# A change to a kernel

A Trainium2 kernel in raw Bass. Each change is traced through the code before it is run; then its result is given, and at the end why.

## The inputs

The reference program's inputs, by name, type and shape:

~~~text
x: float32 [4096, 128]
adj: float32 [4096, 4096]
L0_gnn_W_proj: float32 [128, 128]
L0_gnn_b_proj: float32 [128]
L0_gnn_W_gcn: float32 [128, 128]
L0_gnn_b_gcn: float32 [128]
L0_ffn_Wg: float32 [8, 128]
L0_ffn_bg: float32 [8]
L0_ffn_W1: float32 [8, 512, 128]
L0_ffn_b1: float32 [8, 512]
L0_ffn_W2: float32 [8, 128, 512]
L0_ffn_b2: float32 [8, 128]
~~~

## The kernel

This version passes the check below. Parts that the changes do not touch are left out, as marked.

~~~python
import numpy as np
import concourse.bass as bass
from concourse import mybir
from contextlib import ExitStack
P = 128
IW = 512
CK = 4
WS = 128.0
WX = 16.0
ROW = 130
TS = 256
def gnn_moe_layer(nc, x, adj_tiles, adj_rows, w_proj, b_proj, w_gcn, b_gcn,
                  w_gate, b_gate, w1, b1, w2, b2, out):
    fp32, bf16, fp16, i32 = mybir.dt.float32, mybir.dt.bfloat16, mybir.dt.float16, mybir.dt.int32
    ALU, ACT, AX = mybir.AluOpType, mybir.ActivationFunctionType, mybir.AxisListType
    N, D = x.shape
    C = N // P
    TOPK = 350
    EPS = 1e-5
    E, H = b2.shape[0], w1.shape[2]
    HB = H // P
    NB = N // IW
    NK = C // CK
    NBUF = 4
    R = 4
    SEG = P // R
    STEPS = 15
    SUB = IW // P
    PIECES = [(0, CK), (CK, 3 * CK), (3 * CK, C)]
    XG = 4
    Q = 2 * SUB
    RS = N + TS
    NT = 2 * N // TS + E - 1
    NX = 8
    F0 = 15
    NG = (NT - F0) // NX
    AHEAD = 2
    NTA = NT + AHEAD
    PW = 512
    NPC = E * H // PW
    WAT = [1 + i for i in range(2 * NPC)]
    NCH = NB * NK
    ORDER = list(range(1, NB // 2 + 1)) + [0] + list(range(NB // 2 + 1, NB))
    START = [19, 27, 35, 43, 47, 51, 58, 65]
    AT_ADD, AT_NORM, AT_TURN, AT_COPY, AT_GATE = 1, 2, 3, 3, 4
    AT_CHOOSE, AT_SECOND, AT_EXP, AT_PLACE, AT_PROB, AT_ASSIGN = 4, 5, 5, 6, 6, 6
    LATER = [0] * NB
    OUT = 1
    FIX = NK + OUT + 2
    STEP0 = FIX + 7
    TIE = STEP0 + STEPS
    END = START[-1] + 10
    NOWHERE = 1 << 20
    xs = nc.dram_tensor("routed_rows", (E * RS + TS, ROW), fp32).ap()
    ys = nc.dram_tensor("expert_rows", (2 * N, D), fp32).ap()
    ctx = ExitStack()
    with ctx:
        ctx.enter_context(nc.allow_low_precision(reason="counts of at most 128 are exact"))
        def sb(name, shape, dt=fp32):
            return ctx.enter_context(nc.sbuf_tensor(name, shape, dt))
        def sem(name):
            return ctx.enter_context(nc.semaphore(name))
        xres = sb("xres", [P, C, D])
        g_sb = sb("g_sb", [P, C, D])
        feat_t = sb("feat_t", [P, N])
        w1h, w1l = sb("w1h", [P, E, H], fp16), sb("w1l", [P, E, H], fp16)
        w2h, w2l = sb("w2h", [P, E, HB, D], fp16), sb("w2l", [P, E, HB, D], fp16)
        wstage = sb("wstage", [P, 4, PW])
        abuf = sb("abuf", [P, NBUF, CK, IW])
        tbuf = sb("tbuf", [P, NBUF, CK, IW])
        marks = sb("marks", [P, 2, CK, IW], bf16)
        aug = sb("aug", [P, 2, 2, SUB, ROW])
        xnt = sb("xnt", [P, IW])
        t_flat = tbuf[:, :, :, :].rearrange("p a b c -> p (a b c)")
        xnorm_t = feat_t
        aug_flat = aug[:, :, :, :, :].rearrange("p a b c d -> p (a b c d)")
        h2t = aug_flat[:, 0:2 * IW].rearrange("p (a i) -> p a i", a=2)
        a_flat = abuf[:, :, :, :].rearrange("p a b c -> p (a b c)")
        xld = a_flat[:, 0:NX * 2 * ROW].rearrange("p (n s w) -> p n s w", n=NX, s=2)
        ysb = a_flat[:, 2560:2560 + NX * TS].rearrange("p (n s d) -> p n s d", n=NX, s=2)
        yin = t_flat.rearrange("p (g k c d) -> p g k c d", g=NK, k=2, d=D)
        t_half = t_flat[:, 5632:8192].bitcast(fp16)
        hh = t_half[:, 0:2 * HB * TS].rearrange("p (q h s) -> p q h s", q=2, h=HB)
        hl = t_half[:, 2 * HB * TS:4 * HB * TS].rearrange("p (q h s) -> p q h s", q=2, h=HB)
        xhl = t_half[:, 4 * HB * TS:4 * HB * TS + 4 * TS].rearrange("p (q v s) -> p q v s", q=2, v=2)
        ident = sb("ident", [P, P])
        ident_h = sb("ident_h", [P, P], fp16)
        fold = sb("fold", [P, P])
        nrm = sb("nrm", [P, SUB, D])
        xnorm = [v.rearrange("p (c d) -> p c d", d=D)
                 for v in (nrm[:, :, :].rearrange("p c d -> p (c d)"), xnt[:, :],
                           aug_flat[:, 2 * IW:3 * IW], aug_flat[:, 3 * IW:4 * IW])]
        ones_f = sb("ones_f", [P, P])
        ones_bf = sb("ones_bf", [P, P], bf16)
        before = sb("before", [P, P], bf16)
        same_row = sb("same_row", [P, P], bf16)
        before_row = sb("before_row", [P, P], bf16)
        ones_h = sb("ones_h", [P, P], fp16)
        wp_sb = sb("wp_sb", [P, D])
        wg_sb = sb("wg_sb", [P, D])
# ... lines 101 to 105 left out
        b1_f = sb("b1_f", [E * HB, P])
        b1_h = sb("b1_h", [E * HB, 2, P], fp16)
        b2_f = sb("b2_f", [2, E, D])
        b2_h = sb("b2_h", [2, E, D], fp16)
        b2_hl = sb("b2_hl", [P, E, D], fp16)
        pidx = sb("pidx", [P, 1], i32)
        is_p1 = sb("is_p1", [2, 1])
        is_p0 = sb("is_p0", [2, 1])
        stats = sb("stats", [P, C, 6])
        mean = sb("mean", [P, C])
        var = sb("var", [P, C])
        rstd = sb("rstd", [P, C])
        tmp = sb("tmp", [P, C])
        rowid = sb("rowid", [P, C], i32)
        rowidf = sb("rowidf", [P, C])
# ... lines 121 to 145 left out
        pair = sb("pair", [P, 2], bf16)
        need = sb("need", [P, 1])
        fixrow = sb("fixrow", [P, D])
        fixed = sb("fixed", [P, R])
# ... lines 150 to 180 left out
        bank = [ctx.enter_context(nc.psum_tensor(f"bank{i}", [P, 512], fp32)) for i in range(8)]
# ... lines 182 to 191 left out
        ps_fixt = bank[7][:, 384:384 + P]
        ps_xt = [bank[4 + q][:, 0:TS].bitcast(fp16) for q in range(2)]
        s_x = [sem(f"s_xpiece{i}") for i in range(len(PIECES))]
        s_w = sem("s_w")
# ... lines 196 to 202 left out
        s_b1row = sem("s_b1row")
        s_one = sem("s_one")
        s_const = sem("s_const")
        s_ident = sem("s_ident")
# ... lines 207 to 252 left out
        class RouteSems:
            def __init__(self, v):
                self.r1 = sem("s_r1" + v)
                self.x2 = sem("s_x2" + v)
                self.st = sem("s_st" + v)
                self.ns = sem("s_ns" + v)
                self.xn = sem("s_xn" + v)
                self.r2 = sem("s_r2" + v)
                self.xt = sem("s_xt" + v)
                self.cut = sem("s_cut" + v)
                self.ax = sem("s_ax" + v)
                self.r3 = sem("s_r3" + v)
# ... lines 265 to 270 left out
                self.sl = sem("s_sl" + v)
                self.scat = [sem(f"s_scat{i}" + v) for i in range(2)]
        early, general = RoundSems("_early"), RoundSems("_general")
        routed, rerouted = RouteSems(""), RouteSems("_again")
        fixed_early = sem("s_fixed_early")
        s_padb = sem("s_padb")
        s_padr = sem("s_padr")
# ... lines 278 to 291 left out
        def fetch_rows(eng, f, r):
            eng.wait_ge(f.ids, r + 1)
            eng.sem_inc(s_spare, 1)
            for q in range(R):
                row = eng.value_load(ids[0:1, q:q + 1], min_val=0, max_val=N - 1)
                eng.dma_start(rowval[q * SEG:(q + 1) * SEG, :], adj_rows[bass.ds(row, 1), :]
                              .rearrange("o (s f) -> s (o f)", s=SEG)).then_inc(f.rows, 16)
        def load_experts(nc, eng, t, n):
            return nc.values_load_multi_w_load_instructions(
                tile_ei[0:1, bass.ds(t, n)], engines=[eng.engine], min_val=0, max_val=E - 1,
                skip_runtime_bounds_check_because="tile_ei is min(count, E - 1) of nonnegative counts")[1]
        def read_redo(eng):
            eng.wait_ge(s_redo, 1)
            eng.sem_inc(s_spare, 1)
            return eng.value_load(redo_i[0:1, 0:1], min_val=0, max_val=N)
        def read_rounds(eng):
            eng.wait_ge(s_nr, 1)
            eng.sem_inc(s_spare, 1)
            return eng.value_load(nrounds[0:1, 0:1], min_val=1, max_val=N // R)
        def norm_scale(eng, link, c0, n, fused=True):
            st, mn, vr, rs, tp = (a[:, c0:c0 + n] for a in (stats, mean, var, rstd, tmp))
            eng.tensor_tensor(mn, st[:, :, 1], st[:, :, 4], ALU.add)
            eng.tensor_tensor(vr, st[:, :, 2], st[:, :, 5], ALU.add)
            link(eng.tensor_tensor(tp, st[:, :, 1], st[:, :, 4], ALU.subtract))
            eng.tensor_scalar(mn, mn, 0.5, None, ALU.mult)
            eng.tensor_scalar(vr, vr, 1.0 / D, EPS, ALU.mult, ALU.add)
            if fused:
                link(eng.scalar_tensor_tensor(tp, tp, 0.25, tp, ALU.mult, ALU.mult))
            else:
                link(eng.tensor_tensor(tp, tp, tp, ALU.mult))
                link(eng.tensor_scalar(tp, tp, 0.25, None, ALU.mult))
            link(eng.tensor_tensor(vr, vr, tp, ALU.add))
            link(eng.tensor_scalar(rs.bitcast(i32), vr.bitcast(i32), -0.5, float(0x5F3759DF), ALU.mult, ALU.add))
            link(eng.tensor_scalar(vr, vr, -0.5, None, ALU.mult))
            for step in range(3):
                link(eng.tensor_tensor(tp, rs, rs, ALU.mult))
                link(eng.tensor_tensor(tp, tp, vr, ALU.mult))
                if fused:
                    last = eng.scalar_tensor_tensor(rs, tp, 1.5, rs, ALU.add, ALU.mult)
                else:
                    link(eng.tensor_scalar(tp, tp, 1.5, None, ALU.add))
                    last = eng.tensor_tensor(rs, rs, tp, ALU.mult)
                if step < 2:
                    link(last)
            return last
        block = ctx.enter_context(nc.Block())
        @block.sync
        def _(sp):
            def load_x(i):
                c0, c1 = PIECES[i]
                sp.dma_start(xres[:, c0:c1, :], x[c0 * P:c1 * P, :].rearrange("(c p) d -> p c d", p=P)
                             ).then_inc(s_x[i], 16)
            load_x(0)
            load_x(1)
            for n in range(NCH):
                if n >= NBUF:
                    sp.wait_ge(s_sq, n - NBUF + 1)
                    sp.wait_ge(s_raw, n - NBUF + 1)
                sp.dma_start(abuf[:, n % NBUF, :, :], adj_tiles[n // NK, n % NK, :, :, :]).then_inc(s_a[n % NBUF], 16)
                if n == 0:
                    load_x(2)
            sp.wait_ge(s_padb, 1)
            sp.dma_start(xs[E * RS:E * RS + TS, :].rearrange("(s p) w -> p s w", p=P), pad[:, :, :]
                         ).then_inc(s_pads, 16)
            redo = read_redo(sp)
            with sp.If(redo > 0):
                sp.wait_ge(routed.xn, NB)
                sp.dma_start(xres[:, :, :], x.rearrange("(c p) d -> p c d", p=P)).then_inc(s_xre, 16)
                sp.wait_ge(s_key, 1)
                sp.dma_start(keyrow.rearrange("o (p t) -> o p t", p=P),
# ... lines 362 to 365 left out
                for i in range(2):
                    sp.wait_ge(rerouted.scat[i], NB // 2 * Q * 16)
            sp.wait_ge(s_padr, 1)
            for e in range(E):
                row = sp.value_load(pad_i[0:1, e:e + 1], min_val=0, max_val=E * RS - TS)
                sp.dma_start(xs[bass.ds(row, TS), :].rearrange("(p s) w -> p s w", p=P), pad[:, :, :]
                             ).then_inc(s_pads, 16)
            sp.wait_ge(s_pads, 16 * (E + 1))
            for i in range(2):
                sp.wait_ge(routed.scat[i], NB // 2 * Q * 16)
            sp.wait_ge(s_tab, 1)
            def load_tile(t, u):
                row = sp.value_load(tile_ri[0:1, bass.ds(t, 1)], min_val=0, max_val=E * RS)
                sp.dma_start(xld[:, u, :, :], xs[bass.ds(row, TS), :].rearrange("(p s) w -> p s w", p=P)
                             ).then_inc(s_xl[u], 16)
            for t in range(F0):
# ... lines 382 to 405 left out
        def _(pool):
            links = [0]
            def link(ins):
                links[0] += 1
                ins.then_inc(s_pool, 1)
                pool.wait_ge(s_pool, links[0])
# ... lines 412 to 420 left out
            def load_weights(i):
                if i >= 4:
                    pool.wait_ge(s_split, i - 3)
                pool.dma_start(wstage[:, i % 4, :], w_in[1 - i // NPC][:, i % NPC * PW:(i % NPC + 1) * PW]
                               ).then_inc(s_wst[i % 4], 16)
# ... lines 426 to 434 left out
            link(pool.affine_select(out=fold[:, :], in_=fold[:, :], compare_op=ALU.not_equal, fill=0.0,
                                    base=-2 * (P - 1), pattern=[[1, P]], channel_multiplier=1))
            pool.tensor_copy(ident_h[:, :], ident[:, :]).then_inc(s_one, 1)
            link(pool.memset(ones_h[:, :], WX))
            link(pool.affine_select(out=before[:, :], in_=ones_bf[:, :], compare_op=ALU.is_ge, fill=0.0, base=-1,
# ... lines 440 to 476 left out
            link(pool.tensor_copy(b2_h[:, :, :], b2_f[:, :, :]))
            link(pool.tensor_tensor(b2_f[:, :, :], b2_f[:, :, :], b2_h[:, :, :], ALU.subtract))
            link(pool.tensor_scalar(b2_f[:, :, :], b2_f[:, :, :], is_p1[:, 0:1], 0.0, ALU.mult, ALU.add))
            link(pool.memset(b2_hl[:, :, :], 0.0))
            link(pool.tensor_scalar(b2_hl[0:2, :, :], b2_h[:, :, :], is_p0[:, 0:1], 0.0, ALU.mult, ALU.add))
            pool.tensor_tensor(b2_hl[0:2, :, :], b2_hl[0:2, :, :], b2_f[:, :, :], ALU.add).then_inc(s_const, 1)
            def unit_column():
                pool.wait_ge(s_gp, NK)
                row = aug[:, :, :, :, 0:D].bitcast(fp16)
                pool.memset(row[:, :, :, :, 2 * D - 1:2 * D], 0.0)
                pool.memset(row[:, :, :, :, D - 1:D], 1.0).then_inc(s_one, 1)
            def bias_row():
                pool.wait_ge(s_b1, 2)
                pool.wait_ge(s_split, 2 * NPC)
                for v, dst in enumerate((w1h, w1l)):
                    pool.dma_start(dst[P - 1:P, :, :].rearrange("o e (b p) -> o (e b) p", p=P),
                                   b1_h[:, v, :].rearrange("r (o p) -> r o p", o=1)).then_inc(s_b1row, 16)
            def scatter(i, rs):
                pool.wait_ge(rs.sl, i + 1)
                pool.wait_ge(rs.meta, i + 1)
                pool.wait_ge(rs.ax, i + 1)
                for k in range(2):
                    for cc in range(SUB):
                        pool.indirect_dma_start(
                            xs, bass.IndirectOffsetOnAxis(ap=slots[:, i % 2, k * SUB + cc:k * SUB + cc + 1], axis=0),
                            aug[:, i % 2, k, cc, :], None).then_inc(rs.scat[i % 2], 16)
            unit_column()
            for i in range(8, 2 * NPC):
                load_weights(i)
            bias_row()
            for i, b in enumerate(ORDER):
                if i:
                    scatter(i - 1, routed)
            scatter(NB - 1, routed)
            redo = read_redo(pool)
            with pool.If(redo > 0):
                for b in range(NB):
                    scatter(b, rerouted)
            def store_tile(t, u, loop=True):
                pool.wait_ge(s_yo, t + 1)
                if loop:
                    pool.sem_inc(s_spare, 1)
                for s in range(2):
                    pool.indirect_dma_start(
                        ys, bass.IndirectOffsetOnAxis(ap=xld[:, u, s, D:D + 1].bitcast(i32), axis=0),
                        ysb[:, u, s, :], None, bounds_check=2 * N - 1, oob_is_err=False).then_inc(s_sc[u], 16)
            for t in range(F0):
                store_tile(t, t % NX, loop=False)
            with pool.Fori(0, NG) as g:
                for j in range(NX):
                    store_tile(g * NX + F0 + j, (F0 + j) % NX)
        @block.vector
        def _(dve):
            chain = [s_dve, 0]
            def link(ins):
                chain[1] += 1
                ins.then_inc(chain[0], 1)
                dve.wait_ge(chain[0], chain[1])
            def normal_group(g):
                if g >= XG:
                    dve.wait_ge(s_tr, g - XG + 1)
                for c in range(g * CK, (g + 1) * CK):
                    ins = dve.tensor_scalar(xnorm[g % XG][:, c % CK, :], xres[:, c, :], mean[:, c:c + 1],
                                            rstd[:, c:c + 1], ALU.subtract, ALU.mult)
                ins.then_inc(s_xn1, 1)
            for i, (c0, c1) in enumerate(PIECES):
                dve.wait_ge(s_x[i], 16)
                for c in range(c0, c1):
                    last = dve.bn_stats(stats[:, c, :], xres[:, c, :])
                link(last)
                link(norm_scale(dve, link, c0, c1 - c0))
                for g in range(c0 // CK, c1 // CK):
                    normal_group(g)
            CHAIN = 2 + 3 * STEPS + 1 + 4 + R
            TOTS = STEPS + 1
            links = [0]
            def rlink(f, r, ins):
                links[0] += 1
                ins.then_inc(f.chain, 1)
                dve.wait_ge(f.chain, r * CHAIN + links[0])
            def pick_rows(f, r, row):
                links[0] = 0
                rlink(f, r, dve.max(top[:, :], row))
                dve.tensor_scalar(ids[:, :], top[:, :], -1.0, 0.0, ALU.add, ALU.max).then_inc(f.ids, 1)
                dve.scalar_tensor_tensor(row, row, top[:, R - 1:R], row, ALU.is_lt, ALU.mult)
                rlink(f, r, dve.memset(thr[:, :], 0.0))
            def square_rows(f, r):
                dve.wait_ge(f.rows, (r + 1) * 16 * R)
                dve.scalar_tensor_tensor(rowval[:, :], rowval[:, :], 0.0, rowval[:, :], ALU.max, ALU.mult
                                         ).then_inc(f.rsq, 1)
            def count_candidates(f, r, b):
                rlink(f, r, dve.tensor_tensor(cand[:, :], bits[:, b, :], thr[:, :].bitcast(i32).to_broadcast([P, 4]),
                                              ALU.bitwise_or))
                if b == 0:
                    dve.wait_ge(f.val, r + 1)
                for k in range(1, 4):
                    last = dve.tensor_scalar(rowbf[:, k, :], rowval[:, :], cand[:, k:k + 1].bitcast(fp32), None,
                                             ALU.is_ge, ALU.add, accum_out=ncand[:, k:k + 1])
                last.then_inc(f.part, 1)
            def raise_threshold(f, r, b):
                dve.wait_ge(f.tot, r * TOTS + b + 1)
                rlink(f, r, dve.scalar_tensor_tensor(okc[:, :], ps_ncand, float(TOPK), cand[:, :].bitcast(fp32),
                                                     ALU.is_ge, ALU.mult))
                rlink(f, r, dve.tensor_reduce(thr[:, :], okc[:, :], AX.X, ALU.max))
            def count_ties(f, r):
                dve.tensor_scalar(rowgt[:, :], rowval[:, :], thr[:, 0:1], None, ALU.is_gt, ALU.add,
                                  accum_out=pair[:, 0:1])
                dve.tensor_scalar(roweq[:, :], rowval[:, :], thr[:, 0:1], None, ALU.is_equal, ALU.add,
                                  accum_out=pair[:, 1:2]).then_inc(f.part, 1)
                dve.wait_ge(f.part, (r + 1) * TOTS)
                rlink(f, r, dve.tensor_tensor_scan(rowsc[:, :], ones_f[:, :], roweq[:, :], 0.0, ALU.mult, ALU.add))
            def mask_rows(f, r):
                dve.wait_ge(f.tot, (r + 1) * TOTS)
                rlink(f, r, dve.tensor_scalar(need[:, :], ps_tie[:, 0:1], -1.0, float(TOPK), ALU.mult, ALU.add))
                rlink(f, r, dve.tensor_tensor(need[:, :], need[:, :], ps_tie[:, 1:2], ALU.subtract))
                rlink(f, r, dve.scalar_tensor_tensor(roweq[:, :], rowsc[:, :], need[:, 0:1], roweq[:, :],
                                                     ALU.is_le, ALU.mult))
                rlink(f, r, dve.tensor_tensor(rowgt[:, :], rowgt[:, :], roweq[:, :], ALU.add))
                dve.tensor_tensor(rowgt[:, :], rowgt[:, :], rowval[:, :], ALU.mult).then_inc(f.keep, 1)
            def rows_turned(f, r):
                dve.wait_ge(f.rt, r + 1)
                dve.tensor_copy(row_t[:, :], ps_rowt).then_inc(f.rtc, 1)
            def write_features(f, r):
                dve.wait_ge(f.fix, r + 1)
                dve.sem_inc(s_spare, 1)
                rows = [dve.value_load(ids[0:1, q:q + 1], min_val=0, max_val=N - 1) for q in range(R)]
                for q in range(R):
                    rlink(f, r, dve.tensor_copy(feat_t[:, bass.ds(rows[q], 1)], fixed[:, q:q + 1]))
                assert links[0] == CHAIN, links
            def spread(v):
                return v[:, :].rearrange("p (c o) -> p c o", o=1).to_broadcast([P, SUB, E])
            def first_of_max(src, m, onehot):
                link(dve.tensor_reduce(m[:, :], src, AX.X, ALU.max))
                link(dve.tensor_tensor(hit[:, :, :], src, spread(m), ALU.is_equal))
                link(dve.tensor_tensor(hit[:, :, :], hit[:, :, :], eidx[:, :, :], ALU.mult))
                link(dve.tensor_reduce(pick[:, :], hit[:, :, :], AX.X, ALU.max))
                return dve.tensor_tensor(onehot, eidx[:, :, :], spread(pick), ALU.is_equal)
            def add_features(i, b, rs, scale=False):
                dve.wait_ge(rs.r1, i + 1)
                xb = xres[:, b * SUB:(b + 1) * SUB, :]
                dve.tensor_tensor(xb, xb, ps_x2[:, :].rearrange("p (c d) -> p c d", c=SUB), ALU.add
                                  ).then_inc(rs.x2, 1)
                dve.wait_ge(rs.x2, i + 1)
                for cc in range(SUB):
                    last = dve.bn_stats(stats[:, b * SUB + cc, :], xres[:, b * SUB + cc, :])
                if scale:
                    link(last)
                    last = norm_scale(dve, link, b * SUB, SUB)
                last.then_inc(rs.ns if scale else rs.st, 1)
            def normalise(i, b, rs):
                dve.wait_ge(rs.ns, i + 1)
                if i:
                    dve.wait_ge(rs.r2, i)
                    dve.wait_ge(rs.cut, 2 * i)
                for cc in range(SUB):
                    c = b * SUB + cc
                    last = dve.tensor_scalar(nrm[:, cc, :], xres[:, c, :], mean[:, c:c + 1],
                                             rstd[:, c:c + 1], ALU.subtract, ALU.mult)
                last.then_inc(rs.xn, 1)
            def cut_rows(i, rs):
                q = i % 2
                if i >= 2:
                    dve.wait_ge(rs.scat[q], i // 2 * Q * 16)
                if i == 0:
                    dve.wait_ge(s_one, 2)
                dve.wait_ge(rs.xn, i + 1)
                row = aug[:, q, 0, :, 0:D].bitcast(fp16)
                dve.tensor_copy(row[:, :, 0:D - 1], nrm[:, :, 0:D - 1]).then_inc(rs.cut, 1)
                dve.wait_ge(rs.cut, 2 * i + 1)
                dve.tensor_tensor(row[:, :, D:2 * D - 1], nrm[:, :, 0:D - 1], row[:, :, 0:D - 1], ALU.subtract
                                  ).then_inc(rs.cut, 1)
            def choose(i, b, rs):
                dve.wait_ge(rs.r3, i + 1)
                dve.tensor_tensor(scores[:, :, :], ps_gate.rearrange("p (c e) -> p c e", e=E),
                                  gate_b[:, :].rearrange("p (o e) -> p o e", o=1).to_broadcast([P, SUB, E]), ALU.add
                                  ).then_inc(rs.score, 1)
                dve.wait_ge(rs.score, i + 1)
                if i:
                    dve.wait_ge(rs.r4, i)
                link(first_of_max(scores[:, :, :], m1, oh[:, 0:SUB, :]))
                link(dve.scalar_tensor_tensor(masked[:, :, :], oh[:, 0:SUB, :], -3.0e38, scores[:, :, :],
                                              ALU.mult, ALU.add))
            def choose_second(i, b, rs):
                first_of_max(masked[:, :, :], m2, oh[:, SUB:Q, :]).then_inc(rs.oh, 1)
                dve.tensor_tensor(ex[:, :], m2[:, :], m1[:, :], ALU.subtract).then_inc(rs.df, 1)
            def probabilities(i, b, rs):
                q = i % 2
                for k in range(2):
                    dve.tensor_copy(aug[:, q, k, :, D].bitcast(i32), dest[:, k, b * SUB:(b + 1) * SUB])
                dve.wait_ge(rs.ex, i + 1)
                link(dve.tensor_scalar(p1[:, :], ex[:, :], 1.0, None, ALU.add))
                link(dve.reciprocal(p1[:, :], p1[:, :]))
                link(dve.tensor_scalar(p1[:, :], p1[:, :], 1.0 / (WS * WX), None, ALU.mult))
                dve.tensor_copy(aug[:, q, 0, :, D + 1], p1[:, :])
                dve.tensor_tensor(aug[:, q, 1, :, D + 1], ex[:, :], p1[:, :], ALU.mult).then_inc(rs.meta, 1)
            def assign(i, rs):
                q = i % 2
                dve.wait_ge(rs.r4, i + 1)
                link(dve.tensor_tensor(place[:, :, :], ps_place,
                                       base[:, :].rearrange("p (o e) -> p o e", o=1).to_broadcast([P, Q, E]), ALU.add))
                link(dve.tensor_tensor(place[:, :, :], place[:, :, :], oh[:, :, :], ALU.mult))
                if i >= 2:
                    dve.wait_ge(rs.scat[q], i // 2 * Q * 16)
                dve.tensor_reduce(slots[:, q, :], place[:, :, :], AX.X, ALU.add)
                dve.tensor_tensor(base[:, :], base[:, :], ps_total, ALU.add).then_inc(rs.sl, 1)
                dve.wait_ge(rs.sl, i + 1)
            def counts_out(ib):
                dve.wait_ge(s_pc, ib + 1)
                dve.tensor_copy(count[:, ib * SUB:(ib + 1) * SUB], ps_cnt[ib % 2][:, 0:SUB]).then_inc(s_cnt, 1)
            def mark_positive(n):
                ib, k = n // NK, n % NK
                mark, bits_in = marks[:, ib % 2, :, :], abuf[:, n % NBUF, :, :].bitcast(i32)
# ... lines 689 to 701 left out
            def split_piece(i):
                j = i % NPC
                if i < NPC:
# ... lines 705 to 708 left out
                    dve.wait_ge(s_whi, i + 1)
                    dve.scalar_tensor_tensor(lo, src, WS, hi, ALU.mult, ALU.subtract).then_inc(s_split, 1)
                else:
                    dve.wait_ge(s_fold, j + 1)
                    dve.tensor_copy(w1h[:, j, :], bank[4 + j % 2][:, :]).then_inc(s_whi, 1)
                    dve.wait_ge(s_whi, i + 1)
                    dve.tensor_tensor(w1l[:, j, :], bank[4 + j % 2][:, :], w1h[:, j, :], ALU.subtract
                                      ).then_inc(s_split, 1)
            def split_bias():
                dve.wait_ge(s_b1t, 1)
                link(dve.tensor_scalar(b1_f[:, :], bank[7][0:E * HB, 0:P], WX, None, ALU.mult))
                dve.tensor_copy(b1_h[:, 0, :], b1_f[:, :]).then_inc(s_b1, 1)
                dve.wait_ge(s_b1, 1)
                dve.tensor_tensor(b1_h[:, 1, :], b1_f[:, :], b1_h[:, 0, :], ALU.subtract).then_inc(s_b1, 1)
            for n in range(END):
                if n < NCH:
# ... lines 725 to 730 left out
                if n >= NK and n % NK == OUT + 1:
                    if n // NK <= NB:
                        counts_out(n // NK - 1)
                if n == FIX:
                    dve.wait_ge(s_const, 1)
                    dve.wait_ge(s_cnt, 1)
                    link(dve.tensor_scalar(key0[:, :], count[:, 0:SUB], float(TOPK), None, ALU.is_gt))
                    link(dve.scalar_tensor_tensor(key0[:, :], count[:, 0:SUB], 0.0, key0[:, :], ALU.is_lt, ALU.add))
                    dve.tensor_tensor(key0[:, :], key0[:, :], rowidf[:, 0:SUB], ALU.mult).then_inc(s_key0, 1)
                if n == FIX + 2:
                    dve.wait_ge(s_keyrow0, 16)
                    pick_rows(early, 0, keyrow0[:, :])
                if n == FIX + 5:
                    square_rows(early, 0)
                if STEP0 < n <= TIE:
                    raise_threshold(early, 0, n - STEP0 - 1)
                if STEP0 <= n < TIE:
                    count_candidates(early, 0, n - STEP0)
                if n == TIE:
                    count_ties(early, 0)
                if n == TIE + 1:
                    mask_rows(early, 0)
                if n == TIE + 2:
                    rows_turned(early, 0)
                if n == TIE + 7:
                    write_features(early, 0)
                    dve.memset(tmp[:, :], 0.0).then_inc(fixed_early, 1)
                for i, b in enumerate(ORDER):
                    if n == START[i] + AT_ADD:
                        add_features(i, b, routed, scale=True)
                    if n == START[i] + LATER[i] + AT_NORM:
                        normalise(i, b, routed)
                        cut_rows(i, routed)
                    if n == START[i] + LATER[i] + AT_CHOOSE:
                        choose(i, b, routed)
                    if n == START[i] + LATER[i] + AT_SECOND:
                        choose_second(i, b, routed)
                    if n == START[i] + LATER[i] + AT_PROB:
                        probabilities(i, b, routed)
                    if n == START[i] + LATER[i] + AT_ASSIGN:
                        assign(i, routed)
            dve.wait_ge(s_cnt, NB)
            link(dve.tensor_scalar(flags[:, :], count[:, :], float(TOPK), None, ALU.is_gt))
            link(dve.scalar_tensor_tensor(flags[:, :], count[:, :], 0.0, flags[:, :], ALU.is_lt, ALU.add))
            dve.tensor_reduce(flagged[:, 0:1], flags[:, :], AX.X, ALU.add)
            dve.tensor_reduce(flagged[:, 1:2], flags[:, 0:SUB], AX.X, ALU.add).then_inc(s_flagged, 1)
            dve.wait_ge(s_nflags, 1)
            link(dve.tensor_copy(nflags[:, :], ps_flag[0:1, :]))
            link(dve.tensor_scalar(nflags[:, 1:2], nflags[:, 1:2], float(R), None, ALU.min))
            dve.tensor_tensor(redo_i[:, :], nflags[:, 0:1], nflags[:, 1:2], ALU.subtract).then_inc(s_redo, 1)
            redo = read_redo(dve)
            with dve.If(redo > 0):
                chain[:], before_if = [s_dve2, 0], chain[:]
                for i in range(2):
                    dve.wait_ge(routed.scat[i], NB // 2 * Q * 16)
                link(dve.tensor_copy(base[:, :], base_i[:, :]))
                dve.tensor_tensor(key[:, :], flags[:, :], rowidf[:, :], ALU.mult).then_inc(s_key, 1)
                dve.wait_ge(s_keyrow, 16)
                link(dve.tensor_scalar(keyflag, keyrow, 0.0, None, ALU.is_gt))
                link(dve.tensor_reduce(nflag[:, :], keyflag, AX.X, ALU.add))
                link(dve.tensor_scalar(nflag[:, :], nflag[:, :], 1.0 / R, 0.5 - 0.5 / R, ALU.mult, ALU.add))
                dve.tensor_scalar(nrounds[:, :], nflag[:, :], 1.0, None, ALU.max).then_inc(s_nr, 1)
                rounds = read_rounds(dve)
                with dve.Fori(0, rounds) as r:
                    pick_rows(general, r, keyrow)
                    square_rows(general, r)
                    for b in range(STEPS):
                        count_candidates(general, r, b)
                        raise_threshold(general, r, b)
                    count_ties(general, r)
                    mask_rows(general, r)
                    rows_turned(general, r)
                    write_features(general, r)
                dve.memset(tmp[:, :], 0.0).then_inc(s_fixed, 1)
                dve.wait_ge(s_fixed, 1)
                dve.wait_ge(s_xre, 16)
                for b in range(NB):
                    add_features(b, b, rerouted, scale=True)
                    normalise(b, b, rerouted)
                    cut_rows(b, rerouted)
                    choose(b, b, rerouted)
                    choose_second(b, b, rerouted)
                    probabilities(b, b, rerouted)
                    assign(b, rerouted)
                chain[:] = before_if
            dve.tensor_copy(pad_i[:, :], base[0:1, :]).then_inc(s_padr, 1)
            first = dve.tensor_tensor(tiles[:, :], base[0:1, :], base_i[0:1, :], ALU.subtract)
            link(first)
            link(dve.tensor_scalar(tiles_i[:, :], tiles[:, :], 1.0 / TS, 0.5 - 0.5 / TS, ALU.mult, ALU.add))
            link(dve.tensor_copy(tiles[:, :], tiles_i[:, :]))
            link(dve.tensor_tensor_scan(ends[:, :], ones_f[0:1, 0:E], tiles[:, :], 0.0, ALU.mult, ALU.add))
            link(dve.tensor_scalar(skip[:, :], tiles[:, :], -float(TS), float(RS), ALU.mult, ALU.add))
            TT = [1, NTA, E]
            link(dve.tensor_tensor(past, tnum[:, :, :],
                                   ends[:, :].rearrange("p (o e) -> p o e", o=1).to_broadcast(TT), ALU.is_ge))
            link(dve.tensor_reduce(tile_e[:, :], past, AX.X, ALU.add))
            link(dve.tensor_tensor(jump, past,
                                   skip[:, :].rearrange("p (o e) -> p o e", o=1).to_broadcast(TT), ALU.mult))
            link(dve.tensor_reduce(tile_r[:, :], jump, AX.X, ALU.add))
            link(dve.scalar_tensor_tensor(tile_r[:, :], tnum[:, :, 0], float(TS), tile_r[:, :], ALU.mult, ALU.add))
            dve.tensor_scalar(tile_ei[:, :], tile_e[:, :], float(E - 1), None, ALU.min)
            dve.tensor_scalar(tile_ri[:, :], tile_r[:, :], float(E * RS), None, ALU.min).then_inc(s_tab, 1)
            def copy_x(t, q, fresh=False):
                dve.wait_ge(s_xp, t + 1)
                if not fresh:
                    dve.wait_ge(s_h, (t - 1) * 2)
                dve.tensor_copy(xhl[:, q, :, :].rearrange("p v s -> p (v s)"), ps_xt[q]).then_inc(s_xc, 1)
            def cut_h(t, q):
                for half in range(2):
                    hb = slice(half * 2, half * 2 + 2)
                    dve.wait_ge(s_relu, t * 2 + half + 1)
                    dve.scalar_tensor_tensor(hl[:, q, hb, :].rearrange("p h s -> p (h s)"), bank[2 * q + half][:, :],
                                             0.0, hh[:, q, hb, :].rearrange("p h s -> p (h s)"),
                                             ALU.max, ALU.subtract).then_inc(s_hs, 1)
            copy_x(0, 0, fresh=True)
            copy_x(1, 1, fresh=True)
            for t in range(F0):
                cut_h(t, t % 2)
# ... lines 849 to 853 left out
            for g in range(NK):
                xb = xres[:, g * CK:(g + 1) * CK, :]
                dve.wait_ge(s_yl[g], 16)
                link(dve.tensor_tensor(xb, xb, yin[:, g, 0, :, :], ALU.add))
                dve.tensor_tensor(xb, xb, yin[:, g, 1, :, :], ALU.add).then_inc(s_sum, 1)
        @block.scalar
        def _(act):
# ... lines 861 to 866 left out
            def square_chunk(n):
                act.wait_ge(s_a[n % NBUF], (n // NBUF + 1) * 16)
                if n >= NBUF:
                    act.wait_ge(s_pe, n - NBUF + 1)
                act.activation(tbuf[:, n % NBUF, :, :], abuf[:, n % NBUF, :, :], ACT.Square).then_inc(s_sq, 1)
            def tanh_chunk(n):
                act.wait_ge(s_sq, n + 1)
                act.activation(tbuf[:, n % NBUF, :, :], tbuf[:, n % NBUF, :, :], ACT.Tanh).then_inc(s_t, 1)
            def turned_out(g):
                act.wait_ge(s_tr, g + 1)
                act.activation(xnorm_t[:, g * IW:(g + 1) * IW], [ps_x2, ps_xn][g % 2][:, :], ACT.Copy
                               ).then_inc(s_trc, 1)
            def projected_out(g):
                act.wait_ge(s_proj, g + 1)
                if g >= 2:
                    act.wait_ge(s_gp, g - 1)
                act.activation(h2t[:, g % 2, :], bank[6 + g % 2][:, :], ACT.Tanh, bias=bp_sb[:, 0:1]).then_inc(s_h2, 1)
            def gcn_out(g):
                act.wait_ge(s_gp, g + 1)
                act.activation(g_sb[:, g * CK:(g + 1) * CK, :],
                               ps_feat[1][:, :].rearrange("p (c d) -> p c d", c=CK), ACT.Copy).then_inc(s_g, 1)
# ... lines 888 to 894 left out
            def tanh_rows(f, r):
                act.wait_ge(f.rsq, r + 1)
                act.activation(rowval[:, :], rowval[:, :], ACT.Tanh).then_inc(f.val, 1)
            def features_out(f, r):
                act.wait_ge(f.fmm, r + 1)
                act.activation(fixrow[0:R, :], ps_fixrow, ACT.Copy).then_inc(f.frow, 1)
            def relu_rows(f, r):
                act.wait_ge(f.ft, r + 1)
                act.activation(fixed[:, :], ps_fixt[:, 0:R], ACT.Relu, bias=bg_sb[:, 0:1]).then_inc(f.fix, 1)
            def copy_norm(i, rs):
                q = i % 2
                act.wait_ge(rs.r2, i + 1)
                if i:
                    act.wait_ge(rs.r3, i)
                act.activation(xnt[:, :], ps_xn[:, :], ACT.Copy).then_inc(rs.xt, 1)
                act.wait_ge(rs.cut, 2 * i + 2)
                act.activation(aug[:, q, 1, :, 0:D], aug[:, q, 0, :, 0:D], ACT.Copy).then_inc(rs.ax, 1)
            def exp_diff(i, rs):
                act.wait_ge(rs.df, i + 1)
                act.activation(ex[:, :], ex[:, :], ACT.Exp).then_inc(rs.ex, 1)
            def feat_out(ib):
                act.wait_ge(s_pe, (ib + 1) * NK)
                act.activation(feat_t[:, ib * IW:(ib + 1) * IW], ps_feat[ib % 2][:, :], ACT.Relu,
                               bias=bg_sb[:, 0:1]).then_inc(s_ev, 1)
            for n in range(END):
# ... lines 920 to 931 left out
                if n >= NK and n % NK == (OUT if n < NCH else 0):
                    if n // NK <= NB:
                        feat_out(n // NK - 1)
                if n == FIX:
# ... lines 936 to 944 left out
                if n == TIE + 6:
                    relu_rows(early, 0)
                for i in range(NB):
                    if n == START[i] + LATER[i] + AT_COPY:
                        copy_norm(i, routed)
                    if n == START[i] + LATER[i] + AT_EXP:
                        exp_diff(i, routed)
            redo = read_redo(act)
            with act.If(redo > 0):
                rounds = read_rounds(act)
                with act.Fori(0, rounds) as r:
                    tanh_rows(general, r)
                    features_out(general, r)
                    relu_rows(general, r)
                for b in range(NB):
                    copy_norm(b, rerouted)
                    exp_diff(b, rerouted)
            def relu_h(t, q, fresh=False):
                if not fresh:
                    act.wait_ge(s_y, t - 1)
                for half in range(2):
                    act.wait_ge(s_h, t * 2 + half + 1)
                    act.activation(hh[:, q, half * 2:half * 2 + 2, :].rearrange("p h s -> p (h s)"),
                                   bank[2 * q + half][:, :], ACT.Relu).then_inc(s_relu, 1)
            def y_out(t, u, q):
                act.wait_ge(s_y, t + 1)
                for s in range(2):
                    last = act.activation(ysb[:, u, s, :], bank[6 + q][:, s * D:(s + 1) * D], ACT.Copy,
                                          scale=xld[:, u, s, D + 1:D + 2])
                last.then_inc(s_yo, 1)
            for t in range(F0):
# ... lines 976 to 984 left out
            for g in range(NK):
                act.wait_ge(s_sum, g + 1)
                act.dma_start(out[g * IW:(g + 1) * IW, :].rearrange("(c p) d -> p c d", p=P),
                              xres[:, g * CK:(g + 1) * CK, :]).then_inc(s_out, 16)
        @block.tensor
        def _(pe):
            def transposes(src, dst, done):
                for cc in range(CK):
                    last = pe.transpose(dst[:, cc * P:(cc + 1) * P], src(cc), ident[:, :])
                last.then_inc(done, 1)
            pe.wait_ge(s_ident, 1)
            def turn_group(g):
                pe.wait_ge(s_xn1, g + 1)
                if g >= 2:
                    pe.wait_ge(s_trc, g - 1)
                transposes(lambda cc: xnorm[g % XG][:, cc, :], [ps_x2, ps_xn][g % 2], s_tr)
            def project(g):
                pe.wait_ge(s_trc, g + 1)
                if g >= 2:
                    pe.wait_ge(s_h2, g - 1)
                pe.matmul(bank[6 + g % 2][:, :], wp_sb[:, :], xnorm_t[:, g * IW:(g + 1) * IW],
                          start=True, stop=True).then_inc(s_proj, 1)
            def gcn(g):
                pe.wait_ge(s_h2, g + 1)
                if g:
                    pe.wait_ge(s_g, g)
                for cc in range(CK):
                    last = pe.matmul(ps_feat[1][:, cc * P:(cc + 1) * P], h2t[:, g % 2, cc * P:(cc + 1) * P],
                                     wg_sb[:, :], start=True, stop=True)
                last.then_inc(s_gp, 1)
# ... lines 1015 to 1019 left out
            TOTS = STEPS + 1
            def total_candidates(f, r, b):
                pe.wait_ge(f.part, r * TOTS + b + 1)
                pe.matmul(ps_ncand, same_row[:, :], ncand[:, :], start=True, stop=True).then_inc(f.tot, 1)
            def total_ties(f, r):
                pe.wait_ge(f.part, (r + 1) * TOTS)
                pe.matmul(ps_tie[:, 0:1], same_row[:, :], pair[:, 0:1], start=True, stop=True)
                pe.matmul(ps_tie[:, 1:2], before_row[:, :], pair[:, 1:2], start=True, stop=True
                          ).then_inc(f.tot, 1)
            def turn_rows(f, r):
                pe.wait_ge(f.keep, r + 1)
                pe.transpose(ps_rowt, rowgt[:, :], ident[:, :]).then_inc(f.rt, 1)
            def row_features(f, r, cs=range(C)):
                pe.wait_ge(f.rtc, r + 1)
                for c in cs:
                    last = pe.matmul(ps_fixrow, row_t[:, c::SEG], g_sb[:, c, :], start=(c == 0), stop=(c == C - 1))
                if cs[-1] == C - 1:
                    last.then_inc(f.fmm, 1)
            def turn_features(f, r):
                pe.wait_ge(f.frow, r + 1)
                pe.transpose(ps_fixt, fixrow[:, :], ident[:, :]).then_inc(f.ft, 1)
            def features_back(i, b, rs):
                if i:
                    pe.wait_ge(rs.x2, i)
                transposes(lambda cc: feat_t[:, (b * SUB + cc) * P:(b * SUB + cc + 1) * P], ps_x2, rs.r1)
            def normal_transpose(i, rs):
                pe.wait_ge(rs.xn, i + 1)
                if i:
                    pe.wait_ge(rs.xt, i)
                transposes(lambda cc: nrm[:, cc, :], ps_xn, rs.r2)
            def gate(i, rs):
                pe.wait_ge(rs.xt, i + 1)
                if i:
                    pe.wait_ge(rs.sl, i)
                for cc in range(SUB):
                    dst = ps_gate[:, cc * E:(cc + 1) * E]
                    last = pe.matmul(dst, xnt[:, cc * P:(cc + 1) * P], gate_w[:, :], start=True, stop=True)
                last.then_inc(rs.r3, 1)
            def places(i, rs):
                pe.wait_ge(rs.oh, i + 1)
                pe.matmul(ps_place, before[:, :], oh[:, :, :], start=True, stop=False, skip_group_check=True)
                for j in range(Q - 1):
                    n = Q - 1 - j
                    pe.matmul(ps_place[:, j + 1:, :], ones_bf[:, :],
                              oh[:, j:j + 1, :].to_broadcast([P, n, E]), start=False, stop=(j == Q - 2),
                              skip_group_check=True)
                for j in range(Q):
                    last = pe.matmul(ps_total, ones_bf[:, :], oh[:, j, :], start=(j == 0), stop=(j == Q - 1))
                last.then_inc(rs.r4, 1)
            def chunk_features(n):
                ib, k, buf = n // NK, n % NK, n % NBUF
                if k == 0 and ib >= 2:
                    pe.wait_ge(s_ev, ib - 1)
                if ib == 0:
                    pe.wait_ge(s_g, k + 1)
                pe.wait_ge(s_t, n + 1)
                for cc in range(CK):
                    c = k * CK + cc
                    last = pe.matmul(ps_feat[ib % 2][:, :], g_sb[:, c, :], tbuf[:, buf, cc, :],
                                     start=(c == 0), stop=(c == C - 1))
                last.then_inc(s_pe, 1)
            def block_counts(ib):
                if ib >= 2:
                    pe.wait_ge(s_cnt, ib - 1)
                if ib == 0:
                    pe.wait_ge(s_const, 1)
                pe.wait_ge(s_ind, 2 * ib + 2)
                for s in range(SUB):
                    last = pe.matmul(ps_cnt[ib % 2][:, s:s + 1], marks[:, ib % 2, 0, s * P:(s + 1) * P],
                                     ones_bf[:, 0:1], start=True, stop=True)
                last.then_inc(s_pc, 1)
            for n in range(END):
# ... lines 1092 to 1106 left out
                for i, b in enumerate(ORDER):
                    if n == START[i]:
# ... lines 1109 to 1111 left out
                        if b == 0:
                            pe.wait_ge(fixed_early, 1)
                        features_back(i, b, routed)
                    if n == START[i] + LATER[i] + AT_TURN:
# ... lines 1116 to 1134 left out
                for j in range(NPC):
                    i = NPC + j
                    if n == WAT[i] - 1:
                        if j == 0:
                            pe.wait_ge(s_one, 1)
                            pe.wait_ge(s_trc, NK)
                        pe.wait_ge(s_wst[i % 4], (i // 4 + 1) * 16)
# ... lines 1142 to 1145 left out
            pe.wait_ge(s_flagged, 1)
            pe.matmul(ps_flag, ones_bf[:, :], flagged[:, :], start=True, stop=True).then_inc(s_nflags, 1)
            redo = read_redo(pe)
            with pe.If(redo > 0):
# ... lines 1150 to 1165 left out
            pe.wait_ge(s_tab, 1)
            def turn_x(t, u, q, fresh=False):
                if not fresh:
                    pe.wait_ge(s_xc, t - 1)
                for v in range(2):
                    for s in range(2):
                        last = pe.transpose(ps_xt[q][:, (v * 2 + s) * P:(v * 2 + s + 1) * P],
                                            xld[:, u, s, 0:D].bitcast(fp16)[:, v * D:(v + 1) * D], ident_h[:, :])
                last.then_inc(s_xp, 1)
            def layer1(t, q, e, fresh=False):
                pe.wait_ge(s_xc, t + 1)
                for hb in range(HB):
# ... lines 1178 to 1185 left out
                    if hb % 2:
                        last.then_inc(s_h, 1)
            def layer2(t, q, e, fresh=False):
                if not fresh:
                    pe.wait_ge(s_yo, t - 1)
# ... lines 1191 to 1227 left out
def kernel(**inputs):
# ... lines 1229 to 1232 left out
    N = adj.shape[0]
    C = N // P
    w1, w2, b1 = a["L0_ffn_W1"], a["L0_ffn_W2"], a["L0_ffn_b1"]
    E, H, D = w1.shape
# ... lines 1237 to 1250 left out
    for name, v in laid.items():
        v = np.ascontiguousarray(v)
        arrays["in_" + name] = v
        args.append(nc.dram_tensor("in_" + name, v.shape, mybir.dt.from_np(v.dtype), kind="ExternalInput").ap())
    res = nc.dram_tensor("out_0", a["x"].shape, mybir.dt.float32, kind="ExternalOutput").ap()
# ... lines 1256 to 1259 left out
~~~

## The check

Each version is built for the chip and then run in the instruction-level simulator with its race detector on. The run must end, and the outputs must be finite and agree with the reference within bounds. A version can fail by a data race, a semaphore race, a deadlock, NaN or inf, wrong values, a read of memory that it has not written, or a refusal by the build. The simulator fills memory that was never written with NaN and refuses most reads of bytes that still belong to an earlier tile.

## Change 1, to the kernel above

~~~diff
--- before.py
+++ after.py
@@ -42,9 +42,10 @@
     NCH = NB * NK
     ORDER = list(range(1, NB // 2 + 1)) + [0] + list(range(NB // 2 + 1, NB))
     START = [19, 27, 35, 43, 47, 51, 58, 65]
+    POOLED = 4
     AT_ADD, AT_NORM, AT_TURN, AT_COPY, AT_GATE = 1, 2, 3, 3, 4
     AT_CHOOSE, AT_SECOND, AT_EXP, AT_PLACE, AT_PROB, AT_ASSIGN = 4, 5, 5, 6, 6, 6
-    LATER = [0] * NB
+    LATER = [2] * POOLED + [0] * (NB - POOLED)
     OUT = 1
     FIX = NK + OUT + 2
     STEP0 = FIX + 7
@@ -334,6 +335,28 @@
                 if step < 2:
                     link(last)
             return last
+        def normalise(eng, i, b, rs):
+            eng.wait_ge(rs.ns, i + 1)
+            if i:
+                eng.wait_ge(rs.r2, i)
+                eng.wait_ge(rs.cut, 2 * i)
+            for cc in range(SUB):
+                c = b * SUB + cc
+                last = eng.tensor_scalar(nrm[:, cc, :], xres[:, c, :], mean[:, c:c + 1],
+                                         rstd[:, c:c + 1], ALU.subtract, ALU.mult)
+            last.then_inc(rs.xn, 1)
+        def cut_rows(eng, i, rs):
+            q = i % 2
+            if i >= 2:
+                eng.wait_ge(rs.scat[q], i // 2 * Q * 16)
+            if i == 0:
+                eng.wait_ge(s_one, 2)
+            eng.wait_ge(rs.xn, i + 1)
+            row = aug[:, q, 0, :, 0:D].bitcast(fp16)
+            eng.tensor_copy(row[:, :, 0:D - 1], nrm[:, :, 0:D - 1]).then_inc(rs.cut, 1)
+            eng.wait_ge(rs.cut, 2 * i + 1)
+            eng.tensor_tensor(row[:, :, D:2 * D - 1], nrm[:, :, 0:D - 1], row[:, :, 0:D - 1], ALU.subtract
+                              ).then_inc(rs.cut, 1)
         block = ctx.enter_context(nc.Block())
         @block.sync
         def _(sp):
@@ -500,11 +523,18 @@
                         pool.indirect_dma_start(
                             xs, bass.IndirectOffsetOnAxis(ap=slots[:, i % 2, k * SUB + cc:k * SUB + cc + 1], axis=0),
                             aug[:, i % 2, k, cc, :], None).then_inc(rs.scat[i % 2], 16)
+            def scale(i, b, rs):
+                pool.wait_ge(rs.st, i + 1)
+                norm_scale(pool, link, b * SUB, SUB, fused=False).then_inc(rs.ns, 1)
             unit_column()
             for i in range(8, 2 * NPC):
                 load_weights(i)
             bias_row()
             for i, b in enumerate(ORDER):
+                if i < POOLED:
+                    scale(i, b, routed)
+                    normalise(pool, i, b, routed)
+                    cut_rows(pool, i, routed)
                 if i:
                     scatter(i - 1, routed)
             scatter(NB - 1, routed)
@@ -621,30 +651,10 @@
                     last = dve.bn_stats(stats[:, b * SUB + cc, :], xres[:, b * SUB + cc, :])
                 if scale:
                     link(last)
+                    if i:
+                        dve.wait_ge(rs.xn, i)
                     last = norm_scale(dve, link, b * SUB, SUB)
                 last.then_inc(rs.ns if scale else rs.st, 1)
-            def normalise(i, b, rs):
-                dve.wait_ge(rs.ns, i + 1)
-                if i:
-                    dve.wait_ge(rs.r2, i)
-                    dve.wait_ge(rs.cut, 2 * i)
-                for cc in range(SUB):
-                    c = b * SUB + cc
-                    last = dve.tensor_scalar(nrm[:, cc, :], xres[:, c, :], mean[:, c:c + 1],
-                                             rstd[:, c:c + 1], ALU.subtract, ALU.mult)
-                last.then_inc(rs.xn, 1)
-            def cut_rows(i, rs):
-                q = i % 2
-                if i >= 2:
-                    dve.wait_ge(rs.scat[q], i // 2 * Q * 16)
-                if i == 0:
-                    dve.wait_ge(s_one, 2)
-                dve.wait_ge(rs.xn, i + 1)
-                row = aug[:, q, 0, :, 0:D].bitcast(fp16)
-                dve.tensor_copy(row[:, :, 0:D - 1], nrm[:, :, 0:D - 1]).then_inc(rs.cut, 1)
-                dve.wait_ge(rs.cut, 2 * i + 1)
-                dve.tensor_tensor(row[:, :, D:2 * D - 1], nrm[:, :, 0:D - 1], row[:, :, 0:D - 1], ALU.subtract
-                                  ).then_inc(rs.cut, 1)
             def choose(i, b, rs):
                 dve.wait_ge(rs.r3, i + 1)
                 dve.tensor_tensor(scores[:, :, :], ps_gate.rearrange("p (c e) -> p c e", e=E),
@@ -661,6 +671,8 @@
                 dve.tensor_tensor(ex[:, :], m2[:, :], m1[:, :], ALU.subtract).then_inc(rs.df, 1)
             def probabilities(i, b, rs):
                 q = i % 2
+                if i >= 2:
+                    dve.wait_ge(rs.scat[q], i // 2 * Q * 16)
                 for k in range(2):
                     dve.tensor_copy(aug[:, q, k, :, D].bitcast(i32), dest[:, k, b * SUB:(b + 1) * SUB])
                 dve.wait_ge(rs.ex, i + 1)
@@ -754,13 +766,14 @@
                     rows_turned(early, 0)
                 if n == TIE + 7:
                     write_features(early, 0)
-                    dve.memset(tmp[:, :], 0.0).then_inc(fixed_early, 1)
+                    dve.memset(need[:, :], 0.0).then_inc(fixed_early, 1)
                 for i, b in enumerate(ORDER):
                     if n == START[i] + AT_ADD:
-                        add_features(i, b, routed, scale=True)
+                        add_features(i, b, routed, scale=(i >= POOLED))
                     if n == START[i] + LATER[i] + AT_NORM:
-                        normalise(i, b, routed)
-                        cut_rows(i, routed)
+                        if i >= POOLED:
+                            normalise(dve, i, b, routed)
+                            cut_rows(dve, i, routed)
                     if n == START[i] + LATER[i] + AT_CHOOSE:
                         choose(i, b, routed)
                     if n == START[i] + LATER[i] + AT_SECOND:
@@ -806,8 +819,8 @@
                 dve.wait_ge(s_xre, 16)
                 for b in range(NB):
                     add_features(b, b, rerouted, scale=True)
-                    normalise(b, b, rerouted)
-                    cut_rows(b, rerouted)
+                    normalise(dve, b, b, rerouted)
+                    cut_rows(dve, b, rerouted)
                     choose(b, b, rerouted)
                     choose_second(b, b, rerouted)
                     probabilities(b, b, rerouted)
~~~

### Trace

1. Hunks in order.
 - Constants: `POOLED = 4`, `LATER = [2]*4 + [0]*4`. This shifts the NORM to ASSIGN stages of i=0..3 by two slots.
 - Shared `normalise(eng, ...)` and `cut_rows(eng, ...)`. They touch `nrm`, `xres`, `mean`, `rstd`, `aug`, and the semaphores `ns`, `r2`, `cut`, `scat`, `xn`, `s_one`.
 - Pool gains `scale` (waits `st`, links on `s_pool`, increments `ns`) and runs all three for i<4 ahead of `scatter(i - 1)`.
 - DVE loses its local definitions. `add_features` gains `wait_ge(rs.xn, i)`, and `probabilities` gains a `scat` wait.
 - The early memset moves from `tmp` to `need`. The routed and rerouted calls pass `dve`.

2. Sizes. START has 8 entries, so NB=8. IW=512 gives N=4096, C=32, NK=8, NCH=64, Q=8. FIX=11, STEP0=18, TIE=33, and `write_features` is at n=40. ORDER=[1,2,3,4,0,5,6,7].

3. Are the Pool operands legal? `stats`, `mean`, `var`, `rstd`, `tmp`, `xres`, `nrm` and `aug` are all `sb(...)`, so no PSUM reaches Pool. `fused=False` replaces every `scalar_tensor_tensor` by `tensor_tensor` and `tensor_scalar`. Mixed fp32/fp16 subtraction and a pointer scalar already run on Pool for `b2_f`. The i32 bitcast with `-0.5` and `0x5F3759DF` goes through fp32, where a rounding difference only moves the seed of three Newton steps. Nothing illegal appears.

4. Is Pool's `norm_scale` ordered against itself? `mn` and `vr` are written unlinked, then `link(tp)` waits. Each Q7 core handles its own 16 partitions in order, so the third operation's completion covers the first two. The halved `mn` is unlinked, but the later linked operations and the final `ns` increment cover it before `normalise` reads `mean`. In the non-fused branch `tp*tp`, `*0.25`, `tp+1.5` and `rs*tp` are linked. The final one carries `ns`, which `eng.wait_ge(rs.ns, i + 1)` meets.

5. Does Pool read finished inputs? DVE adds into `xres`, waits `x2`, runs four `bn_stats`, and the last increments `st`; Pool waits `st >= i+1`. `nrm` at i=0 was also `xnorm[0]`, read by PE in `turn_group`. DVE's `r1 >= 1` came from PE's `features_back`, issued after those transposes, so `st` carries that order. For later trips, `r2 >= i` and `cut >= 2i` protect `nrm`.

6. Semaphores with two incrementers.
 - `ns`: Pool makes 1..4, DVE makes 5..8. DVE's i=4 waits `xn >= 4` before `norm_scale`, and Pool's fourth `xn` follows its own wait for `ns >= 4`.
 - `xn`: DVE's fifth comes after `cut >= 8`, which Pool reaches only after its wait for `xn >= 4`.
 - `cut`: Pool waits for 1, 3, 5 and 7, and its eighth increment follows the last of these. DVE waits for 8 and then makes 9 and 10.
 - `st`: only DVE increments it, 1..4.
 No foreign increment can satisfy an earlier wait.

7. What did DVE lose with `cut_rows`? First, `s_one >= 2` at i=0. `probabilities(0)` writes `aug[..., D]` and D+1, bytes that `h2t` and `xnorm[2]` once covered. `choose(0)` waited `r3 >= 1`, from PE's gate, which follows all `gcn` and `turn_group` reads in PE order. The `unit_column` memsets touch fp16 columns D-1 and 2D-1 only, inside 0:D, disjoint from D and D+1.

8. Second, the `scat` wait at i=2 and 3. The `D` columns are written before `assign`'s own wait, so the question is whether scatter(0) may still read them. The added line waits for `scat[0] >= 128`, eight DMAs of 16, which is all of scatter(0). Could increments of scatter(2) fill that count? scatter(2) waits `meta >= 3`, made at the end of `probabilities(2)`. i=3 is the same on `scat[1]`. i=4 waits 256, with scatter(0) and scatter(2) both done and scatter(4) gated. This matches the Trainium skill's DMA page, by which only the full count means landed.

9. `aug` between Pool, ACT and DMA. Pool's `cut_rows(2)` rewrites `aug[:,0,0]`; ACT's read in `copy_norm(0)` precedes `ax`, which Pool waited for in scatter(0), and `scat[0] >= 128` follows. ACT writes plane 1 only after `cut >= 2i+2`. DVE's `cut_rows(4)` waits 256, behind scatter(2), which waited `ax >= 3`.

10. Deadlock, first trips. Pool i=0 needs `st` 1, at DVE n=20. PE turns at n=24, ACT copies at 24, choose(0) is at 25, prob and assign at 27. Pool i=1 needs `st` 2 at n=28, then issues scatter(0), whose `sl`, `meta` and `ax` are complete. Middle: i=2 needs `st` 3 at n=36; its `cut_rows` needs scatter(0), already issued; then scatter(1), with assign(1) at n=35.

11. The handover. Pool i=3: `st` 4 at n=44, `r2 >= 3` from n=40, and `cut_rows(3)` needs scatter(1), issued in the previous trip. Then comes scatter(2), with assign(2) at n=43. DVE n=48 waits `xn >= 4`: reachable. DVE n=49 runs normalise(4), needing `r2 >= 4` from PE n=48; `cut_rows(4)` needs scatter(2), issued. At n=49 choose(3) is visited first and waits gate(3), on PE n=49, which depends on ACT n=48. At n=51 DVE does prob(3) and assign(3), then choose(4). PE does places(3), then gate(4), which waits `sl >= 4`. ACT at n=50 does exp(3), then copy_norm(4), whose `r3 >= 4` is from n=49. No cycle. Last trip: i=7 uses the old DVE path, with scatter(7) after the loop.

12. Overlap of i=3 and i=4 buffers. `m1`, `ex`, `oh` and `scores` are rewritten by choose(4) and choose_second(4) only after assign(3) on the same engine. `ps_xn` is guarded by `xt`, `ps_gate` by `sl`, and `ps_x2` by `x2`.

13. Pool now has to finish its preamble before choose(0) at n=25. `bias_row` waits `s_split` 16 and `s_b1` 2. WAT runs 1..16 if NPC=8; the calls of `split_piece` and `split_bias` are in left-out lines, so their slots are not visible. The weight work is laid out for n near 16. A bias split placed after n=25 would hang, but nothing printed shows it.

14. `tmp` to `need`: Pool writes `tmp` columns from n=20 onward, so the old full memset at n=40 would have raced. `need` is used only by DVE, after the masks of n=34. The redo memset of `tmp` comes after DVE has seen `xn >= 4`. SP's reload waits `routed.xn >= 8`, covering Pool's `xres` reads.

15. Names: `normalise` and `cut_rows` are defined outside the block with `nrm`, `aug` and `s_one` in scope; `rs.st` exists. For rerouted blocks `xn >= i` comes from DVE's own previous trip.

16. Weighing. The riskiest new access is DVE's write of `aug[..., D]` while Pool owns the cut; it is closed by the added `scat` wait in `probabilities`. The handover of `ns` is closed by `dve.wait_ge(rs.xn, i)`. What remains is the unseen slot of the bias split and the unseen PSUM layout. The forecast is a pass.

Verdict before the run: it passes the check (chance of passing: 85 in 100).

### Result

The version passed the check. It also gave the right result on a Trainium2 chip.

## Why change 1 passed

A near version failed with a data race:

~~~text
RaceCondition: Single-core race (core 0)
WRITE(aug) without proper synchronization with prior op READ(aug) that updates s_scat0 to 16, but this WRITE only waited on s_scat0 >= 0. The prior op is SDMA packets on SWDGE queue 0 (qPoolDynamic) engines 0,1,2,3,4,5,6,7,8,9,10,11,12,13,14,15 (#23 on engine 0).
Prior Instruction I-1193 :  PL DMACopy out=[dt.float32@routed_rows_set:[[130, 35072], [1, 130]]] in=[dt.float32@aug_set:[[2080, 128], [1, 130]], dt.int32@slots_set:[[16, 128], [1, 1]], R[Pool_last_index_1191]] queue=qPoolDynamic mode=Copy oob_is_err=True cce_op=AluOpType.bypass single_packet=False ant_dge_precooked=False  update:S[s_scat0]+=16
[cut]
~~~

From that version to this one:

~~~diff
--- before.py
+++ after.py
@@ -652,4 +652,6 @@
                 if scale:
                     link(last)
+                    if i:
+                        dve.wait_ge(rs.xn, i)
                     last = norm_scale(dve, link, b * SUB, SUB)
                 last.then_inc(rs.ns if scale else rs.st, 1)
@@ -670,4 +672,6 @@
             def probabilities(i, b, rs):
                 q = i % 2
+                if i >= 2:
+                    dve.wait_ge(rs.scat[q], i // 2 * Q * 16)
                 for k in range(2):
                     dve.tensor_copy(aug[:, q, k, :, D].bitcast(i32), dest[:, k, b * SUB:(b + 1) * SUB])
~~~

The weak place is column `D` of `aug`. While DVE ran `cut_rows`, its wait on `rs.scat[q]` also covered DVE's later write of `aug[:, q, k, :, D]` in `probabilities`. For i=2 and 3 the change moves `cut_rows` and that wait to Pool, and a wait binds only the engine that makes it. `assign` has its own wait, but it comes after `probabilities`.

The added `dve.wait_ge(rs.scat[q], i // 2 * Q * 16)` closes this. At i=2 it asks for 1*8*16 = 128, which is all eight DMAs of scatter(0). scatter(2) cannot supply any of that count, because it waits for `meta >= 3`, made at the end of `probabilities(2)`.

The near version lacks this line, and also the `dve.wait_ge(rs.xn, i)` in `add_features`. That second line runs in the routed pass only for i >= 4, after `probabilities(2)`, so it cannot order the write at i=2; it guards the handover of `ns` and the shown message does not concern it. The message names a WRITE of `aug` that waited on `s_scat0 >= 0`, against a Pool DMA reading `aug` that brings `s_scat0` to 16, which is the first DMA of scatter(0). The writer is cut off; likely it is the `tensor_copy` into column `D` in `probabilities(2)`. The later `D + 1` write follows `rs.ex`, whose `exp_diff(2)` ACT issues only after `copy_norm(2)` has waited for `cut >= 6`, and so after Pool's own wait for 128.

The deciding rule, that a wait on a DMA's semaphore orders an access behind that DMA only if it reaches the DMA's full count, comes from the message and the Trainium skill's DMA page.

The trace in hindsight. The forecast was right. Step 8 decided it: it saw that the `D` columns are written before `assign`'s wait, counted 128 and 256, and used `meta >= 3` to rule out a count filled by scatter(2). Steps 5 and 7 rest partly on left-out lines for where PE issues `turn_group` and `gcn`. Step 13 left the slots of `split_piece` and `split_bias` open, and the PSUM layout was also unseen; the pass shows no hang or conflict from them in the simulator, and the chip run gave the right result. Step 8 did not note that the `D + 1` write is already ordered through ACT, so only the `D` write needed the new line.

To carry over. When a block containing a wait on a DMA's semaphore moves to another engine, list every later access on the old engine that relied on that wait, and check that each is still ordered after a wait for the full DMA count, either its own engine's or another engine's that it follows through a chain of waits.
